# A change to a kernel

A Trainium2 kernel in raw Bass. Each change is traced through the code before it is run; then its result is given, and at the end why.

## The inputs

From the reference program:

~~~python
kernel_name = 'mk_seq_preln_d1_jaxref_r4_c6da50'
_drawn_inputs = setup_inputs
def setup_inputs(seed: int=0):
    np.random.seed(seed)
    _w = jnp.asarray
    def _L0_attn_setup():
        import jax, jax.numpy as jnp
        import numpy as np
        B, T, D = (4, 1024, 256)
        HD = 64
        H = D // HD
        C = 64
        key = jax.random.key(seed)
        k1, k2, k3 = jax.random.split(key, 3)
        out = jax.random.normal(k1, (B, T, D), jnp.float32)
        W_write = jax.random.normal(k2, (D, D), jnp.float32) * 0.03
        W_read = jax.random.normal(k3, (D, D), jnp.float32) * 0.03
        decay = jnp.full((H,), 4.6, jnp.float32)
        log_alpha = jnp.log(jnp.full((H,), 0.03, jnp.float32))
        return {'out': out, 'W_write': W_write, 'W_read': W_read, 'decay': decay, 'log_alpha': log_alpha}
    _L0_attn_in = _L0_attn_setup()
    def _L0_ffn_setup():
        import jax, jax.numpy as jnp
        import numpy as np
        NUM_EXPERTS = 8
        TOP_K = 2
        key = jax.random.key(seed)
        ks = jax.random.split(key, 6)
        B, S, D, F = (2, 512, 256, 1024)
        E = NUM_EXPERTS
        sd = 1.0 / np.sqrt(D)
        sf = 1.0 / np.sqrt(F)
        return {'x': jax.random.normal(ks[0], (B, S, D), dtype=jnp.float32), 'gate_w': jax.random.normal(ks[1], (E, D), dtype=jnp.float32) * sd, 'w1': jax.random.uniform(ks[2], (F, E, D), dtype=jnp.float32, minval=-sd, maxval=sd), 'b1': jax.random.uniform(ks[3], (E, F), dtype=jnp.float32, minval=-sd, maxval=sd), 'w2': jax.random.uniform(ks[4], (D, E, F), dtype=jnp.float32, minval=-sf, maxval=sf), 'b2': jax.random.uniform(ks[5], (E, D), dtype=jnp.float32, minval=-sf, maxval=sf)}
    _L0_ffn_in = _L0_ffn_setup()
    _d = {'L0_attn_out': _L0_attn_in['out'], 'L0_attn_W_write': _L0_attn_in['W_write'], 'L0_attn_W_read': _L0_attn_in['W_read'], 'L0_attn_decay': _L0_attn_in['decay'], 'L0_attn_log_alpha': _L0_attn_in['log_alpha'], 'L0_ffn_gate_w': _L0_ffn_in['gate_w'], 'L0_ffn_w1': _L0_ffn_in['w1'], 'L0_ffn_b1': _L0_ffn_in['b1'], 'L0_ffn_w2': _L0_ffn_in['w2'], 'L0_ffn_b2': _L0_ffn_in['b2']}
    _x0 = _d['L0_attn_out']
    _d['L0_attn_out'] = jax.random.normal(jax.random.fold_in(jax.random.key(seed), 1), (2, 2048, 256), dtype=_x0.dtype)
    del _x0
    return _d
def setup_inputs(seed=0):
    import zlib
    import numpy as np
    out = dict(_drawn_inputs(seed))
    spreads = {'L0_attn_decay': (4.599999904632568, 0.2), 'L0_attn_log_alpha': (-3.5065579414367676, 0.2)}
    factors = {'L0_ffn_b1': 8.0, 'L0_ffn_b2': 8.0}
    for name, (base, spread) in spreads.items():
        noise = np.random.default_rng([zlib.crc32(name.encode()), seed]).standard_normal(out[name].shape)
        drawn = base * np.exp(spread * noise) if base else spread * noise
        out[name] = jnp.asarray(drawn.astype(out[name].dtype))
    for name, factor in factors.items():
        out[name] = (out[name] * factor).astype(out[name].dtype)
    return out
~~~

## The kernel

This version passes the check below. Parts that the changes do not touch are left out, as marked.

~~~python
from contextlib import ExitStack
import numpy as np
import concourse.bass as bass
from concourse import mybir
F32 = mybir.dt.float32
F16 = mybir.dt.float16
BF16 = mybir.dt.bfloat16
I32 = mybir.dt.int32
U32 = mybir.dt.uint32
ALU = mybir.AluOpType
ACT = mybir.ActivationFunctionType
AX = mybir.AxisListType
P = 128
B, T, D = 2, 2048, 256
H, HD = 4, 64
E, F = 8, 1024
KD = D // P
# ... lines 18 to 29 left out
ROW = D + E + 1
# ... lines 31 to 56 left out
CONST = {}
# ... lines 58 to 61 left out
    CONST[_name] = (_at, _width)
    _at += _width
NCONST = _at
# ... lines 65 to 88 left out
def build(nc, x, w_write, w_read, decay, log_alpha, gate_w, experts, b1, b2, const, out):
    with ExitStack() as ctx:
        def sb(name, shape, dt=F32):
            return ctx.enter_context(nc.sbuf_tensor(name, shape, dt))
        def sem(name):
            return ctx.enter_context(nc.semaphore(name))
        sent = nc.dram_tensor("sent_rows", (E * CAP, ROW), F32, kind="Internal").ap()
        x_rows = x.rearrange("b t d -> (b t) d")
        weights = sb("weights", [P, (NPIECE + AHEAD) * PIECE])
        halves = weights[:].bitcast(F16)
        consts = sb("consts", [P, NCONST])
        def const_of(name, rows=P):
            a, w = CONST[name]
            return consts[0:rows, a:a + w]
        ident = const_of("ident")
        before = const_of("before")
        before16 = sb("before16", [P, P], BF16)
        ones16 = sb("ones16", [P, P], BF16)
        ww16 = sb("ww16", [P, 2, KD * D], F16)
        wwT16 = ww16[:].rearrange("p h (k d) -> p h k d", k=KD)
        wrT = sb("wrT", [P, KD, D])
        gateT = sb("gateT", [P, KD, E])
        gam = sb("gam", [P, H])
        lng = sb("lng", [P, H + KD])
        alphas = sb("alphas", [P, H + KD])
        decayM = sb("decayM", [P, 2, KD, P])
        decayQ = sb("decayQ", [P, KD, P])
        decayK = sb("decayK", [P, H])
        decayC = sb("decayC", [P, KD])
# ... lines 118 to 121 left out
        base = sb("base", [P, E])
        token_i = sb("token_i", [P, 2 * NCH], I32)
        pad = sb("pad", [P, 2, ROW])
        padrow_i = sb("padrow_i", [P, 2], I32)
# ... lines 126 to 129 left out
        zrow = compare[:, 0:2 * D]
        tab_i = sb("tab_i", [P, 2 * NT], I32)
# ... lines 132 to 146 left out
        xt = carve(2 * 2 * D).rearrange("p (s b d) -> p s b d", s=2, b=2)
        xn = carve(2 * 2 * D).rearrange("p (s b d) -> p s b d", s=2, b=2)
        xnT = carve(2 * 2 * KD * (P + 1)).bitcast(F16).rearrange("p (h s b k t) -> p h s b k t", h=2, s=2, b=2, k=KD)
        keys = carve(2 * 2 * D).rearrange("p (s b d) -> p s b d", s=2, b=2)
        queries = carve(2 * 2 * D).rearrange("p (s b k t) -> p s b k t", s=2, b=2, k=KD)
        vals = carve(2 * D).rearrange("p (b d) -> p b d", b=2)
        scores = carve(2 * H * P).rearrange("p (b s k t) -> p b s k t", b=2, s=2, k=KD)
        state = carve(B * KD * HD).rearrange("p (b k i) -> p b k i", b=2, k=KD)
        end_early = at[0]
        res = carve(4 * 2 * D)
        readsT = carve(2 * 2 * KD * (P + 1)).rearrange("p (s b k t) -> p s b k t", s=2, b=2, k=KD)
        xmT = carve(2 * D).rearrange("p (b k t) -> p b k t", b=2, k=KD)
# ... lines 159 to 164 stand in the diff
        turned = carve(2 * 2 * KD * TILE // 2).bitcast(F16).rearrange("p (s h k t) -> p s h k t", s=2, h=2, k=KD)
        b2_cur = carve(2 * D).rearrange("p (s d) -> p s d", s=2)
        act = carve(2 * 2 * TILE).rearrange("p (s w) -> p s w", s=2)
        h_hi = carve(4 * TILE).bitcast(F16).rearrange("p (s w) -> p s w", s=4)
        h_lo = carve(4 * TILE).bitcast(F16).rearrange("p (s w) -> p s w", s=4)
        yout = carve(4 * D).rearrange("p (s d) -> p s d", s=4)
# ... lines 171 to 180 left out
        stats1 = by_batch(small(B * 6))
        moments1 = by_batch(small(B * 2))
        rs1, shift1, gain1 = ([small(B) for _ in range(2)] for _ in range(3))
# ... lines 184 to 193 left out
        slot_i = small(ROWS * B * 2, I32).rearrange("p (s w) -> p s w", s=ROWS)
# ... lines 195 to 220 left out
        const_in = sem("const_in")
        decay_in = sem("decay_in")
        proj_in = sem("proj_in")
        read_in = sem("read_in")
        gate_in = sem("gate_in")
        setup_act = sem("setup_act")
# ... lines 227 to 232 stand in the diff
        zrow_out = sem("zrow_out")
        S = {n: sem(n) for n in (
            "stats1_done", "moments1_done", "ve1_done", "rs1_done", "shift1_done", "gain1_done", "xn_done", "xT_ps", "xT_done", "xcol_done", "xlo_done",
            "res_done", "keys_done", "queries_done", "val_ps", "val_done", "score_ps", "score_done",
# ... lines 237 to 241 left out
        early_done = sem("early_done")
        wide_done = sem("wide_done")
        half_done = sem("half_done")
        table_step = sem("table_step")
        pad_out = sem("pad_out")
        padrow_done = sem("padrow_done")
        pad_sent = sem("pad_sent")
        b2_in = [sem(f"b2_in{s}") for s in range(2)]
        tile_ld = [sem(f"tile_ld{s}") for s in range(4)]
        rows_ld = [sem(f"rows_ld{s}") for s in range(2)]
        S2 = {n: sem(n) for n in ("gate_done", "turned_done", "thi_done", "tlo_done", "prep_done", "h_ps", "act_done", "hhi_done", "hhi_act_done", "split_done", "l2_done", "ylow_done", "ybias_done",
                                  "yout_done", "last_ps")}
        added = sem("added")
        block = ctx.enter_context(nc.Block())
        def active(n, lag):
            return 0 <= n - lag < NCH
        def reached(eng, name, n):
            if n >= 0:
                eng.wait_ge(S[name], n + 1)
        def loaded(eng, slot_sem, n, par):
            if n >= 0:
                eng.wait_ge(slot_sem, (n - par) * 8 + 16)
# ... lines 264 to 273 left out
        def res_of(n):
            a = (n % 4) * (B * D)
            return res[:, a:a + B * D].rearrange("p (b d) -> p b d", b=B)
        def both(rows, n):
            return rows[0:B * T, :].rearrange("(b t) d -> t b d", b=B)[n * P:(n + 1) * P]
# ... lines 279 to 298 left out
        def _(sp):
            def load_x(n, par):
                reached(sp, "res_done", n - 2)
                reached(sp, "xn_done", n - 2)
                sp.dma_start(xt[:, par], both(x_rows, n)).then_inc(x_in[par], 16)
# ... lines 304 to 309 stand in the diff
            sp.dma_start(b1T[:], b1).then_inc(gate_in, 16)
            def load_piece(j):
                reached(sp, "wlo_done", j - 4)
                o = (j + AHEAD) * PIECE
# ... lines 314 to 320 stand in the diff
                        load_piece(j)
                if n == 3:
                    sp.wait_ge(setup_pool, 3)
                    sp.dma_start(out[TOK:TOK + TILE, :].rearrange("(p c) d -> p (c d)", c=2),
                                 zrow).then_inc(zrow_out, 16)
                if n == NCH + 1:
                    sp.wait_ge(early_done, 1)
                    for m in range(NCH - LAG - ROWS, NCH - LAG):
                        scattered(sp, m)
                    for name in ("res_done", "xT_ps"):
                        reached(sp, name, NCH - 1)
                    reached(sp, "keys_done", NCH - 2)
                    load_rows(0)
                    load_rows(1)
                if active(n, 3):
                    m = n - 3
                    reached(sp, "x1_done", m)
                    if active(n, 1):
                        reached(sp, "res_done", m + 2)
                    sp.dma_start(both(out, m), res_of(m)).then_inc(x1_out[1 - par], 16)
                if n >= PACED:
                    for j, passed in zip(splits(n + 1), ("score_ps", "read_ps", "read_ps")):
                        reached(sp, passed, n - 2)
                        load_piece(j)
            def load_rows(i):
                came(sp, "turned_done", i - 2)
                n = rows_of(i)
                r = sp.value_load(tile_row_i[0:1, i:i + 1], min_val=0, max_val=E * CAP - n)
                for q in range(NQ):
                    sp.dma_start(tile_rows[q * SQ:(q + 1) * SQ, i % 2, 0:n * KD].rearrange("j (g c) -> j g c", c=KD * SQ),
                                 sent[bass.ds(r, n), q * KD * SQ:(q + 1) * KD * SQ].rearrange("(g j) c -> j g c", j=SQ)
                                 ).then_inc(rows_ld[i % 2], 16)
                added_unit(sp, UNIT[i + 1] - 9)
                for c, u in enumerate(units(i)):
                    sp.dma_start(tile_in[:, u % 8], sent[bass.ds(r + c * P, P), D:ROW]).then_inc(tile_ld[i % 4], 16)
            def load_bias(i):
                came(sp, "ybias_done", UNIT[max(i - 1, 0)] - 1)
                e = sp.value_load(tile_exp_i[0:1, i:i + 1], min_val=0, max_val=E - 1)
                sp.dma_start(b2_cur[:, i % 2], b2[bass.ds(e, 1), :].to_broadcast([P, D])).then_inc(b2_in[i % 2], 16)
            stage_one(step, 0)
            step(NCH + 2)
            for name in ("val_ps", "score_ps"):
                reached(sp, name, NCH - 1)
            load_bias(0)
            for i in range(2, NT):
                if i == NE:
                    for e in range(E - 1):
                        sp.dma_start(sent[e * CAP:e * CAP + TILE, :].rearrange("(p c) w -> p (c w)", c=2),
                                     pad[:].rearrange("p c w -> p (c w)")).then_inc(pad_out, 16)
                    sp.wait_ge(wide_done, 1)
                    for m in range(NCH - ROWS, NCH):
                        scattered(sp, m)
                    sp.wait_ge(pad_out, 16 * (E - 1))
                    sp.wait_ge(pad_sent, 32)
                if i == NE + 1:
                    sp.wait_ge(half_done, 1)
# ... lines 377 to 380 left out
        def _(pool):
            pool.memset(minus_half[:], -0.5).then_inc(setup_pool, 1)
            pool.memset(zcol[:], 0.0)
            pool.memset(state[:], 0.0)
            last = pool.memset(readsT[:, 0, :, :, 0:1], 0.0)
            last.then_inc(setup_pool, 1)
# ... lines 387 to 394 stand in the diff
                        (3, moments2, ve2, rs2, shift2, "moments2_done", "ve2_done", "rs2_done", "shift2_done",
                         "xm_done", 0)):
                    if active(n, lag):
# ... lines 398 to 400 left out
                        pool.tensor_scalar(ve, moments[:, :, 1], EPS, None, ALU.add)
                        pool.tensor_scalar(shift, moments[:, :, 0], -1.0, None, ALU.mult).then_inc(S[mid], 1)
# ... lines 403 to 405 left out
                        pool.tensor_tensor(shift, shift, rs, ALU.mult).then_inc(S[last], 1)
                if active(n, 5):
# ... lines 408 to 410 left out
                    for b in range(B):
                        for k in range(2):
                            at_bk = slot_i[:, m % ROWS, 2 * b + k:2 * b + k + 1]
                            pool.indirect_dma_start(
# ... lines 415 to 422 stand in the diff
                            out=sent, out_offset=bass.IndirectOffsetOnAxis(ap=padrow_i[:, c:c + 1], axis=0),
                            in_=pad[:, c, :], in_offset=None).then_inc(pad_sent, 16)
            stage_one(step, 0)
            def add(i):
# ... lines 427 to 434 left out
                for u in units(i):
                    came(pool, "ybias_done", u)
                    at_u = tile_in[:, u % 8, E:E + 1].bitcast(I32)
# ... lines 438 to 448 left out
        def _(a):
            for src, dst in ((decay, gam), (log_alpha, alphas)):
                a.dma_start(dst[:, 0:H], src.rearrange("(a h) -> a h", a=1).to_broadcast([P, H])).then_inc(decay_in, 16)
            a.wait_ge(decay_in, 32)
            a.activation(gam[:], gam[:], ACT.Exp, scale=-1.0).then_inc(setup_act, 1)
            a.wait_ge(setup_dve, 3)
            a.activation(lng[:, 0:H], gam[:], ACT.Ln).then_inc(setup_act, 1)
# ... lines 456 to 466 stand in the diff
                                        bias=alphas[:, h:h + 1])
                last.then_inc(setup_act, 1)
            def split_high(j):
                a.wait_ge(w_in[j % 4], 16 * (j // 4 + 1))
                reached(a, "wlo_done", j - AHEAD)
                a.activation(halves[:, j * 2 * PIECE:j * 2 * PIECE + PIECE], weights[:, (j + AHEAD) * PIECE:(j + AHEAD + 1) * PIECE],
                             ACT.Copy, scale=WSCALE).then_inc(S["whi_done"], 1)
# ... lines 474 to 485 left out
            def exponential(m):
                reached(a, "shifted_done", m)
                a.activation(shifted, shifted, ACT.Exp).then_inc(S["exp_done"], 1)
            def late_exponential():
                reached(a, "shifted_done", NCH - 1)
                a.activation(late_shifted[:], late_shifted[:], ACT.Exp).then_inc(S["exp_done"], 2)
            def ready_gelu():
                a.activation(warm[:], zcol[:, 0], ACT.Gelu_apprx_tanh)
# ... lines 494 to 500 stand in the diff
                                        bias=shift2[:, b:b + 1])
                last.then_inc(S["xm_done"], 1)
            def chunk_keys(m):
                s = m % 2
                reached(a, "xn_done", m)
                reached(a, "state_ps", m - 2)
                for h in range(H):
                    d = slice(h * HD, (h + 1) * HD)
                    last = a.activation(keys[:, s, :, d], xn[:, s, :, d], ACT.Copy,
                                        scale=decayK[:, h:h + 1])
                last.then_inc(S["keys_done"], 1)
            def chunk_values(m):
# ... lines 513 to 515 left out
                a.activation(vals, ps_val, ACT.Copy, scale=1.0 / WSCALE).then_inc(S["val_done"], 1)
            def chunk_normalise(m):
                s = m % 2
                reached(a, "shift1_done", m)
# ... lines 520 to 526 stand in the diff
            def reads_high(m):
                s = m % 2
                reached(a, "read_ps", m)
# ... lines 530 to 542 left out
            def last_column(m):
# ... lines 544 to 547 left out
                for k in range(KD):
                    src = zcol[:, 0:B] if m == NCH else ps_xT_of(m)[:, :, k, 0:1]
                    a.activation(queries[:, s, :, k, P - 1:P], src, ACT.Copy, scale=decayQ[:, k, P - 1:P])
                src = zcol[:] if m == NCH else ps_xT_of(m)[:, :, :, 0:1].rearrange("p b k t -> p (b k) t")
                a.activation(xnT[:, 0, s, :, :, P:P + 1].rearrange("p b k t -> p (b k) t"), src,
# ... lines 553 to 562 stand in the diff
                if 1 < n <= NCH + 1:
                    last_column(n - 1)
                if active(n, 1):
# ... lines 566 to 568 left out
                if active(n, 1):
                    chunk_residual(n - 1)
                if active(n, 5):
                    exponential(n - 5)
                if 1 <= n < NCH:
                    chunk_keys(n - 1)
                for j in splits(n)[1:2] if len(splits(n)) > 2 else ():
                    split_high(j)
                if active(n, 2):
                    chunk_values(n - 2)
                if active(n, 4):
# ... lines 580 to 582 left out
                if active(n, 0):
# ... lines 584 to 586 left out
                if active(n, 3):
                    normalise(n - 3)
                if n == NCH + 1:
# ... lines 590 to 606 stand in the diff
                came(a, "h_ps", g)
                if g == GROUP[i]:
                    came(a, "prep_done", i)
# ... lines 610 to 615 left out
                for m in range(per):
                    mm = per * (g - GROUP[i]) + m
                    last = a.activation(act[:, g % 2, m * n:(m + 1) * n], ps_h[:, g % 2, m * n:(m + 1) * n],
                                        ACT.Gelu_apprx_tanh, scale=1.0 / WSCALE, bias=b1_cur[:, i % 2, mm:mm + 1])
                last.then_inc(S2["act_done"], 1)
            def gated_bias(i):
# ... lines 622 to 624 left out
                for u in units(i):
                    a.activation(yout[:, u % 4], b2_cur[:, i % 2], ACT.Copy,
                                 scale=gate_cur[:, u % 8:u % 8 + 1]).then_inc(S2["yout_done"], 1)
# ... lines 628 to 656 left out
        def _(v):
            v.memset(ones16[:], 1.0).then_inc(setup_dve, 1)
            def split_low(j):
                reached(v, "whi_done", j)
                v.scalar_tensor_tensor(out=halves[:, j * 2 * PIECE + PIECE:(j + 1) * 2 * PIECE],
                                       in0=weights[:, (j + AHEAD) * PIECE:(j + AHEAD + 1) * PIECE], scalar=WSCALE,
                                       in1=halves[:, j * 2 * PIECE:j * 2 * PIECE + PIECE], op0=ALU.mult,
                                       op1=ALU.subtract).then_inc(S["wlo_done"], 1)
            def moments(n):
                reached(v, "stats1_done", n)
                reached(v, "ve1_done", n - 1)
                for b in range(B):
                    last = v.bn_aggr(moments1[:, b], stats1[:, b])
                last.then_inc(S["moments1_done"], 1)
# ... lines 671 to 681 left out
            def choose(m):
                reached(v, "top_at_done", m)
                v.tensor_tensor(pick[:], const_of("experts").unsqueeze(1).unsqueeze(1).to_broadcast([P, B, 2, E]),
# ... lines 685 to 689 left out
            def weigh_gates(m):
# ... lines 691 to 693 left out
                v.tensor_tensor(masked, shifted, mask[:], ALU.mult).then_inc(S["masked_done"], 1)
            def late_place(m):
                reached(v, "rank_ps", m)
                reached(v, "base_done", m - 1)
                v.tensor_tensor(slots, ps_rank, base[:].unsqueeze(1).to_broadcast([P, B, E]),
                                ALU.add).then_inc(S["slots_done"], 1)
                scattered(v, m - ROWS)
                v.tensor_copy(row[:, m % ROWS, :, ROW - 1].bitcast(I32),
                              token_i[:, 2 * m:2 * m + 2]).then_inc(S["token_done"], 1)
                reached(v, "slots_done", m)
                v.tensor_tensor(base[:], ps_total, base[:], ALU.add).then_inc(S["base_done"], 1)
                v.tensor_tensor(picked[:], pick[:], slots.unsqueeze(2).to_broadcast([P, B, 2, E]),
                                ALU.mult).then_inc(S["picked_done"], 1)
# ... lines 707 to 710 left out
            def late_gates():
# ... lines 712 to 716 left out
                v.tensor_tensor(late_masked[:], by_chunk, late_mask[:], ALU.mult).then_inc(S["masked_done"], 2)
# ... lines 718 to 721 left out
                for m in (LATE, NCH - 1):
                    scattered(v, m - ROWS)
                    c = m - LATE
                    v.tensor_tensor(row[:, m % ROWS, :, D:D + E], late_masked[:, c],
                                    late_rsum[:, c * B:(c + 1) * B].unsqueeze(2).to_broadcast([P, B, E]),
                                    ALU.mult).then_inc(S["gates_done"], 1)
# ... lines 728 to 733 stand in the diff
                v.reciprocal(rsum, esum).then_inc(S["rsum_done"], 1)
                reached(v, "slots_done", m)
                v.tensor_tensor(base[:], ps_total, base[:], ALU.add).then_inc(S["base_done"], 1)
                v.tensor_tensor(picked[:], pick[:], slots.unsqueeze(2).to_broadcast([P, B, 2, E]),
                                ALU.mult).then_inc(S["picked_done"], 1)
# ... lines 739 to 741 left out
                v.tensor_tensor(row[:, m % ROWS, :, D:D + E], masked, rsum.unsqueeze(2).to_broadcast([P, B, E]),
                                ALU.mult).then_inc(S["gates_done"], 1)
                v.tensor_copy(row[:, m % ROWS, :, ROW - 1].bitcast(I32),
                              token_i[:, 2 * m:2 * m + 2]).then_inc(S["token_done"], 1)
# ... lines 746 to 749 left out
            def residual(m):
                reached(v, "proj_ps", m)
                reached(v, "res_done", m)
                v.tensor_tensor(res_of(m), ps_proj, res_of(m), ALU.add).then_inc(S["x1_done"], 1)
            def residual_stats(m):
                reached(v, "moments2_done", m - 1)
                reached(v, "x1_done", m)
                for b in range(B):
                    last = v.bn_stats(stats2[:, b], res_of(m)[:, b])
# ... lines 759 to 767 left out
                reached(v, "top_at_done", m - 1)
                v.tensor_copy(logit, ps_logit).then_inc(S["logit_done"], 1)
# ... lines 770 to 778 stand in the diff
                reached(v, "read_ps", m)
                reached(v, "state_done", m - 1)
                for k in range(KD):
                    last = v.scalar_tensor_tensor(out=state[:, :, k], in0=state[:, :, k], scalar=decayC[:, k:k + 1],
                                                  in1=ps_state[:, :, k], op0=ALU.mult, op1=ALU.add)
# ... lines 784 to 798 left out
            def weigh_scores(m):
                reached(v, "score_ps", m)
                reached(v, "read_ps", m - 1)
                for b in range(B):
                    last = v.tensor_tensor(scores[:, b].rearrange("p s k t -> p s (k t)"), ps_score[:, :, b],
                                           decayM[:].rearrange("p s k t -> p s (k t)"), ALU.mult)
                last.then_inc(S["score_done"], 1)
# ... lines 806 to 812 stand in the diff
                                           decayQ[:, :, 0:P - 1], ALU.mult)
                last.then_inc(S["queries_done"], 1)
            def step(n):
                if n == NCH:
                    early_count()
                if active(n, 0):
                    chunk_stats(n)
                if active(n, 5):
                    largest(n - 5)
                if active(n, 3):
                    carry(n - 3)
                if active(n, 0):
                    moments(n)
                if active(n, 5):
                    choose(n - 5)
                if active(n, 1):
# ... lines 829 to 833 left out
                if active(n, 1):
                    chunk_queries(n - 1)
                if active(n, 3):
# ... lines 837 to 839 left out
                if active(n, 3):
                    residual_stats(n - 3)
                if active(n, 5):
                    weigh_gates(n - 5)
                if active(n, 3):
# ... lines 845 to 847 left out
                if active(n, 2):
                    weigh_scores(n - 2)
                if active(n, 5):
                    place(n - 5)
                if active(n, 4):
# ... lines 853 to 867 left out
            def count_full(rows, steps, n):
                c3 = cmp[:, 0:E * n].rearrange("p (e j) -> p e j", e=E)
                link(v.tensor_tensor(c3, rows.unsqueeze(2).to_broadcast([P, E, n]),
                                     const_of(steps).unsqueeze(1).to_broadcast([P, E, n]), ALU.is_gt))
# ... lines 872 to 880 left out
                link(v.scalar_tensor_tensor(out=spare, in0=base[:], scalar=float(1 - TILE), in1=const_of("region"),
                                            op0=ALU.add, op1=ALU.subtract))
# ... lines 883 to 902 left out
                v.scalar_tensor_tensor(out=firsts, in0=firsts, scalar=float(TILE), in1=const_of("region"),
                                       op0=ALU.mult, op1=ALU.add)
# ... lines 905 to 977 left out
            def prepare(i):
# ... lines 979 to 993 left out
                for u in units(i):
                    last = v.tensor_scalar(gate_scaled[:, u % 8:u % 8 + 1], gate_cur[:, u % 8:u % 8 + 1], 1.0 / WSCALE,
                                           None, ALU.mult)
# ... lines 997 to 1018 left out
            def finish(i):
                came(v, "yout_done", UNIT[i + 1] - 1)
                came(v, "l2_done", GROUP[i + 1] - 1)
                for u in units(i):
                    v.scalar_tensor_tensor(out=yout[:, u % 4], in0=ps_y[u % 4][:, 1],
                                           scalar=gate_scaled[:, u % 8:u % 8 + 1], in1=yout[:, u % 4], op0=ALU.mult,
                                           op1=ALU.add).then_inc(S2["ylow_done"], 1)
                for u in units(i):
                    came(v, "ylow_done", u)
                    v.scalar_tensor_tensor(out=yout[:, u % 4], in0=ps_y[u % 4][:, 0],
                                           scalar=gate_scaled[:, u % 8:u % 8 + 1], in1=yout[:, u % 4], op0=ALU.mult,
                                           op1=ALU.add).then_inc(S2["ybias_done"], 1)
            def finish_last():
                came(v, "yout_done", UNIT[NT] - 1)
                for c, u in enumerate(units(NT - 1)):
                    v.wait_ge(S2["last_ps"], c + 1)
                    for part, signal in ((1, "ylow_done"), (0, "ybias_done")):
                        if part == 0:
                            came(v, "ylow_done", u)
                        v.scalar_tensor_tensor(out=yout[:, u % 4], in0=ps_y[u % 4][:, part],
                                               scalar=gate_scaled[:, u % 8:u % 8 + 1], in1=yout[:, u % 4], op0=ALU.mult,
                                               op1=ALU.add).then_inc(S2[signal], 1)
            def forget():
                v.wait_ge(setup_act, 1)
                v.tensor_scalar(gam[:], gam[:], 1.0, None, ALU.add).then_inc(setup_dve, 1)
                v.wait_ge(setup_dve, 2)
                v.reciprocal(gam[:], gam[:]).then_inc(setup_dve, 1)
            def spread_heads():
                for got, table in ((1, alphas), (2, lng)):
                    v.wait_ge(setup_act, got)
                    for side in range(2):
# ... lines 1050 to 1066 stand in the diff
                for b in range(B):
# ... lines 1068 to 1081 stand in the diff
            def projections_low():
# ... lines 1083 to 1095 stand in the diff
            chunk_stats(1)
# ... lines 1097 to 1114 stand in the diff
                split_low(j)
            stage_one(step, 3)
            m = NCH - 3
# ... lines 1118 to 1189 left out
        def _(pe):
            three = [(k, x, w) for k in range(KD) for x, w in HIGH_LOW]
            def keep_warm(times):
                for _ in range(times):
                    pe.matmul(psum[:, 6, 0:P], ones16[:], ones16[:], start=True, stop=True)
# ... lines 1195 to 1219 left out
                        last = pe.matmul(ps_logit[:, b], xmT[:, b, k], gateT[:, k], start=(k == 0),
                                         stop=(k == KD - 1))
                last.then_inc(S["logit_ps"], 1)
# ... lines 1223 to 1229 stand in the diff
                pe.matmul(ps_rank, before16[:], mask_of(m), start=True, stop=True)
                pe.matmul(ps_rank[:, 1], ones16[:], mask_of(m)[:, 0], start=False, stop=True, skip_group_check=True)
                pe.matmul(ps_total, ones16[:], mask_of(m)[:, 0], start=True, stop=False)
                pe.matmul(ps_total, ones16[:], mask_of(m)[:, 1], start=False, stop=True).then_inc(S["rank_ps"], 1)
            def turn_chunk(m):
# ... lines 1235 to 1238 left out
                for b in range(B):
                    for k in range(KD):
                        last = pe.transpose(ps_xT_of(m)[:, b, k], xn[:, s, b, k * P:(k + 1) * P], ident)
                last.then_inc(S["xT_ps"], 1)
            def weigh(m):
# ... lines 1244 to 1246 left out
                for b in range(B):
                    for side in range(2):
                        d = slice(side * HD, (side + 1) * HD)
                        for k in range(KD):
                            for at, (x, y) in enumerate(HIGH_LOW):
                                last = pe.matmul(ps_score[:, side, b, k * P:(k + 1) * P],
# ... lines 1253 to 1255 left out
            def values(m):
# ... lines 1257 to 1259 left out
                if m == 0:
                    pe.wait_ge(setup_dve, 9)
# ... lines 1262 to 1266 left out
            def reads(m):
# ... lines 1268 to 1271 left out
                if m == 0:
                    pe.wait_ge(setup_pool, 2)
                reached(pe, "score_done", m)
                reached(pe, "read_done", m - 1)
                for b in range(B):
                    for k in range(KD):
                        for side in range(2):
                            h = 2 * k + side
                            pe.matmul(ps_read[side * HD:(side + 1) * HD, b, k], vals[:, b, h * HD:(h + 1) * HD],
                                      scores[:, b, side, k], start=(b == 0 and k == 0), stop=True,
                                      skip_group_check=True)
                for b in range(B):
                    for k in range(KD):
                        for side in range(2):
                            d = slice(side * HD, (side + 1) * HD)
# ... lines 1287 to 1289 left out
            def states(m):
# ... lines 1291 to 1294 left out
                for b in range(B):
                    for h in range(H):
# ... lines 1297 to 1300 left out
            def step(n):
                if active(n, 1):
                    turn_chunk(n - 1)
                if active(n, 3):
                    project(n - 3)
                if active(n, 4):
                    turn_normed(n - 4)
                if active(n, 2):
                    values(n - 2)
                if active(n, 2):
                    weigh(n - 2)
                if active(n, 5):
# ... lines 1313 to 1315 left out
                if active(n, 4):
                    score_experts(n - 4)
# ... lines 1318 to 1328 stand in the diff
            states(0)
            stage_one(step, 3)
            def w1_of(e, k, lo, m):
                return halves[:, bass.ds(e * EW + ((2 * k + lo) * PIECE + m * P), P)]
            def w2_of(e, m):
                both_halves = halves[:, bass.ds(e * EW + (2 * (2 + m // 4) * PIECE + m % 4 * D), 2 * PIECE)]
                return both_halves.rearrange("p (l c) -> p l c", l=2)[:, :, 0:D]
# ... lines 1336 to 1449 left out
~~~

## The check

Each version is built for the chip and then run in the instruction-level simulator with its race detector on. The run must end, and the outputs must be finite and agree with the reference within bounds. A version can fail by a data race, a semaphore race, a deadlock, NaN or inf, wrong values, a read of memory that it has not written, or a refusal by the build. The simulator fills memory that was never written with NaN and refuses most reads of bytes that still belong to an earlier tile.

## Change 1, to the kernel above

~~~diff
--- before.py
+++ after.py
@@ -159,6 +159,8 @@
         row_words = carve(ROWS * 2 * ROW)
         row = row_words.rearrange("p (s b w) -> p s b w", s=ROWS, b=2)
         ww_words = row_words[:, 0:KD * D]
+        third_x = row_words[:, 4 * ROW:4 * ROW + 2 * D].rearrange("p (b d) -> p b d", b=2)
+        x_of = lambda m: third_x if m == 2 else xt[:, m % 2]
         end_one = at[0]
         at[0] = 0
         tile_rows = carve(2 * 4 * TILE // 2).rearrange("p (s w) -> p s w", s=2)
@@ -227,6 +229,10 @@
         setup_dve = sem("setup_dve")
         setup_pool = sem("setup_pool")
         x_in = [sem(f"x_in{s}") for s in range(2)]
+        third_in = sem("third_in")
+        decay_masked = sem("decay_masked")
+        casts_done = sem("casts_done")
+        first_gain = sem("first_gain")
         w_in = [sem(f"w_in{s}") for s in range(4)]
         row_out = [sem(f"row_out{s}") for s in range(ROWS)]
         x1_out = [sem(f"x1_out{s}") for s in range(2)]
@@ -304,6 +310,7 @@
             load_x(0, 0)
             load_x(1, 1)
             sp.dma_start(consts[:], const).then_inc(const_in, 16)
+            sp.dma_start(third_x, both(x_rows, 2)).then_inc(third_in, 16)
             sp.dma_start(ww_words, w_write.rearrange("p k d -> p (k d)")).then_inc(proj_in, 16)
             sp.dma_start(wrT[:], w_read).then_inc(read_in, 16)
             sp.dma_start(gateT[:], gate_w).then_inc(gate_in, 16)
@@ -314,7 +321,7 @@
                 sp.dma_start(weights[:, o:o + PIECE], experts[j]).then_inc(w_in[j % 4], 16)
             def step(n):
                 par = n % 2
-                if active(n + 1, 0) and n > 0:
+                if active(n + 1, 0) and n > 1:
                     load_x(n + 1, 1 - par)
                 if n < PACED:
                     for j in splits(n + 1):
@@ -387,8 +394,34 @@
             pool.memset(zrow, 0.0).then_inc(setup_pool, 1)
             pool.memset(pad[:], 0.0).then_inc(setup_pool, 1)
             pool.wait_ge(setup_pool, 1)
+            def mask_decay():
+                pool.wait_ge(const_in, 16)
+                pool.wait_ge(setup_act, 4)
+                for side in range(2):
+                    for k in range(KD):
+                        pool.tensor_tensor(decayM[:, side, k, :], decayM[:, side, k, :], before,
+                                           ALU.mult).then_inc(decay_masked, 1)
+            def first_residual(m):
+                s = m % 2
+                pool.tensor_scalar(gain1[s], rs1[s], 1.0, None, ALU.add).then_inc(first_gain, 1)
+                pool.wait_ge(first_gain, m + 1)
+                for b in range(B):
+                    last = pool.tensor_scalar(res_of(m)[:, b], xt[:, s, b], gain1[s][:, b:b + 1], shift1[s][:, b:b + 1],
+                                              ALU.mult, ALU.add)
+                last.then_inc(S["res_done"], 1)
+            def casts():
+                pool.tensor_copy(base[:], const_of("region")).then_inc(casts_done, 1)
+                pool.tensor_copy(token_i[:], const_of("token")).then_inc(casts_done, 1)
+                pool.tensor_copy(before16[:], before).then_inc(casts_done, 1)
+                pool.wait_ge(setup_pool, 4)
+                for c in range(2):
+                    a0 = CONST["padtoken"][0] + c
+                    pool.tensor_copy(pad[:, c, ROW - 1:ROW].bitcast(I32), consts[:, a0:a0 + 1]).then_inc(casts_done, 1)
+                pool.tensor_copy(padrow_i[:], const_of("padrow")).then_inc(padrow_done, 1)
             def step(n):
                 par = n % 2
+                if n == 2:
+                    first_residual(0)
                 for lag, moments, ve, rs, shift, got, mid, end, last, used, ago in (
                         (0, moments1, ve1, rs1[par], shift1[par], "moments1_done", "ve1_done", "rs1_done",
                          "shift1_done", "res_done", 1),
@@ -415,8 +448,10 @@
                                 out=sent, out_offset=bass.IndirectOffsetOnAxis(ap=at_bk, axis=0),
                                 in_=row[:, m % ROWS, b, :], in_offset=None).then_inc(row_out[m % ROWS], 16)
                 if n == 2:
-                    pool.wait_ge(setup_pool, 4)
-                    pool.wait_ge(setup_dve, 14)
+                    mask_decay()
+                    first_residual(1)
+                    casts()
+                    pool.wait_ge(casts_done, 5)
                     pool.wait_ge(padrow_done, 1)
                     for c in range(2):
                         pool.indirect_dma_start(
@@ -456,11 +491,12 @@
             a.wait_ge(setup_act, 2)
             a.wait_ge(const_in, 16)
             a.activation(decayK[:], lng[:, 0:H], ACT.Exp, scale=const_of("left")).then_inc(setup_act, 1)
-            a.wait_ge(setup_dve, 7)
-            for k in range(KD):
-                a.activation(decayQ[:, k, :], const_of("index"), ACT.Exp, scale=lng[:, H + k:H + k + 1],
-                             bias=alphas[:, H + k:H + k + 1]).then_inc(setup_act, 1)
-            a.activation(decayC[:], lng[:, H:H + KD], ACT.Exp, scale=float(P)).then_inc(setup_act, 1)
+            def fades():
+                a.wait_ge(setup_dve, 7)
+                for k in range(KD):
+                    a.activation(decayQ[:, k, :], const_of("index"), ACT.Exp, scale=lng[:, H + k:H + k + 1],
+                                 bias=alphas[:, H + k:H + k + 1]).then_inc(setup_act, 1)
+                a.activation(decayC[:], lng[:, H:H + KD], ACT.Exp, scale=float(P)).then_inc(setup_act, 1)
             def decay_table():
                 for h in range(H):
                     last = a.activation(decayM[:, h % 2, h // 2, :], const_of("gap"), ACT.Exp, scale=lng[:, h:h + 1],
@@ -494,7 +530,7 @@
             def normalise(m):
                 reached(a, "shift2_done", m)
                 if m < 2:
-                    a.wait_ge(setup_dve, 14)
+                    a.wait_ge(setup_dve, 9)
                 scattered(a, m - ROWS)
                 for b in range(B):
                     last = a.activation(row[:, m % ROWS, b, 0:D], res_of(m)[:, b], ACT.Identity, scale=rs2[:, b:b + 1],
@@ -520,7 +556,7 @@
                 reached(a, "keys_done", m - 2)
                 reached(a, "xT_ps", m - 2)
                 for b in range(B):
-                    last = a.activation(xn[:, s, b], xt[:, s, b], ACT.Identity, scale=rs1[s][:, b:b + 1],
+                    last = a.activation(xn[:, s, b], x_of(m)[:, b], ACT.Identity, scale=rs1[s][:, b:b + 1],
                                         bias=shift1[s][:, b:b + 1])
                 last.then_inc(S["xn_done"], 1)
                 a.activation(gain1[s], rs1[s], ACT.Copy, bias=1.0).then_inc(S["gain1_done"], 1)
@@ -553,10 +589,12 @@
                              ACT.Copy).then_inc(S["xcol_done"], 1)
             def chunk_residual(m):
                 s = m % 2
-                reached(a, "gain1_done", m)
+                reached(a, "gain1_done", m - 2)
+                if m == 2:
+                    reached(a, "res_done", 1)
                 loaded(a, x1_out[s], m - 4, s)
                 for b in range(B):
-                    last = a.activation(res_of(m)[:, b], xt[:, s, b], ACT.Identity, scale=gain1[s][:, b:b + 1],
+                    last = a.activation(res_of(m)[:, b], x_of(m)[:, b], ACT.Identity, scale=gain1[s][:, b:b + 1],
                                         bias=shift1[s][:, b:b + 1])
                 last.then_inc(S["res_done"], 1)
             def step(n):
@@ -590,17 +628,18 @@
                     exponential(NCH - 3)
                 if active(n, 2):
                     reads_high(n - 2)
+            decay_table()
             chunk_high(0)
             chunk_high(1)
-            a.wait_ge(setup_act, 6)
+            fades()
+            a.wait_ge(setup_act, 7)
             last_column(1)
-            decay_table()
             chunk_keys(0)
             chunk_values(0)
             chunk_normalise(2)
-            chunk_keys(1)
             split_high(0)
             reads_high(0)
+            chunk_keys(1)
             stage_one(step, 3)
             def gelu(g):
                 i = GROUP_TILE[g]
@@ -728,6 +767,8 @@
             def place(m):
                 reached(v, "rank_ps", m)
                 reached(v, "base_done", m - 1)
+                if m == 0:
+                    v.wait_ge(casts_done, 2)
                 v.tensor_tensor(slots, ps_rank, base[:].unsqueeze(1).to_broadcast([P, B, E]),
                                 ALU.add).then_inc(S["slots_done"], 1)
                 reached(v, "esum_done", m)
@@ -770,9 +811,12 @@
             def chunk_stats(m):
                 s = m % 2
                 reached(v, "moments1_done", m - 1)
-                loaded(v, x_in[s], m, s)
-                for b in range(B):
-                    last = v.bn_stats(stats1[:, b], xt[:, s, b])
+                if m == 2:
+                    v.wait_ge(third_in, 16)
+                else:
+                    v.wait_ge(x_in[s], 16 * (m // 2 + 1 - (m > 2 and s == 0)))
+                for b in range(B):
+                    last = v.bn_stats(stats1[:, b], x_of(m)[:, b])
                 last.then_inc(S["stats1_done"], 1)
             def carry(m):
                 reached(v, "state_ps", m)
@@ -806,7 +850,7 @@
             def chunk_queries(m):
                 s = m % 2
                 if m == 0:
-                    v.wait_ge(setup_act, 6)
+                    v.wait_ge(setup_act, 7)
                 reached(v, "read_ps", m - 2)
                 for b in range(B):
                     last = v.tensor_tensor(queries[:, s, b, :, 0:P - 1], ps_xT_of(m)[:, b, :, 1:P],
@@ -1050,17 +1094,6 @@
                         rows = slice(side * HD, (side + 1) * HD)
                         v.tensor_copy(table[rows, H:H + KD],
                                       table[rows, 0:H].rearrange("p (k s) -> p k s", s=2)[:, :, side]).then_inc(setup_dve, 1)
-            def casts():
-                v.wait_ge(const_in, 16)
-                v.tensor_copy(base[:], const_of("region")).then_inc(setup_dve, 1)
-                v.tensor_copy(token_i[:], const_of("token")).then_inc(setup_dve, 1)
-                v.tensor_copy(before16[:], before).then_inc(setup_dve, 1)
-                v.wait_ge(setup_pool, 4)
-                for c in range(2):
-                    a0 = CONST["padtoken"][0] + c
-                    v.tensor_copy(pad[:, c, ROW - 1:ROW].bitcast(I32), consts[:, a0:a0 + 1]).then_inc(setup_dve, 1)
-                v.tensor_copy(padrow_i[:], const_of("padrow")).then_inc(padrow_done, 1)
-                v.wait_ge(setup_dve, 14)
             def first_normalise(m):
                 s = m % 2
                 reached(v, "shift1_done", m)
@@ -1068,14 +1101,6 @@
                     last = v.tensor_scalar(xn[:, s, b], xt[:, s, b], rs1[s][:, b:b + 1], shift1[s][:, b:b + 1],
                                            ALU.mult, ALU.add)
                 last.then_inc(S["xn_done"], 1)
-            def first_residual(m):
-                s = m % 2
-                v.tensor_scalar(gain1[s], rs1[s], 1.0, None, ALU.add).then_inc(S["gain1_done"], 1)
-                reached(v, "gain1_done", m)
-                for b in range(B):
-                    last = v.tensor_scalar(res_of(m)[:, b], xt[:, s, b], gain1[s][:, b:b + 1], shift1[s][:, b:b + 1],
-                                           ALU.mult, ALU.add)
-                last.then_inc(S["res_done"], 1)
             def projections_high():
                 v.wait_ge(proj_in, 16)
                 v.tensor_scalar(ww16[:, 0], ww_words, WSCALE, None, ALU.mult).then_inc(setup_dve, 1)
@@ -1083,13 +1108,6 @@
                 v.wait_ge(setup_dve, 8)
                 v.scalar_tensor_tensor(out=ww16[:, 1], in0=ww_words, scalar=WSCALE, in1=ww16[:, 0], op0=ALU.mult,
                                        op1=ALU.subtract).then_inc(setup_dve, 1)
-            def mask_decay():
-                v.wait_ge(setup_act, 7)
-                for side in range(2):
-                    for k in range(KD):
-                        v.tensor_tensor(decayM[:, side, k, :], decayM[:, side, k, :], before,
-                                        ALU.mult).then_inc(setup_dve, 1)
-                v.wait_ge(setup_dve, 18)
             chunk_stats(0)
             moments(0)
             forget()
@@ -1097,18 +1115,15 @@
             moments(1)
             first_normalise(0)
             spread_heads()
-            first_residual(0)
+            chunk_stats(2)
             first_normalise(1)
+            moments(2)
             chunk_low(0)
-            first_residual(1)
             projections_high()
             chunk_low(1)
             projections_low()
-            casts()
-            chunk_stats(2)
-            moments(2)
             chunk_queries(0)
-            mask_decay()
+            v.wait_ge(decay_masked, 4)
             weigh_scores(0)
             chunk_queries(1)
             for j in splits(2):
@@ -1223,7 +1238,7 @@
             def rank(m):
                 reached(pe, "mask_done", m)
                 if m == 0:
-                    pe.wait_ge(setup_dve, 18)
+                    pe.wait_ge(casts_done, 3)
                 reached(pe, "x1_done", min(m + 2, NCH - 1))
                 if m > NCH - LAG:
                     reached(pe, "base_done", m - 1)
@@ -1318,11 +1333,12 @@
                 if active(n, 2):
                     reads(n - 2)
             pe.wait_ge(setup_dve, 1)
-            keep_warm(96)
+            keep_warm(86)
             pe.wait_ge(const_in, 16)
             turn_chunk(0)
+            keep_warm(12)
             turn_chunk(1)
-            keep_warm(30)
+            keep_warm(16)
             weigh(0)
             values(0)
             reads(0)
~~~

### Trace

**Step 1. Hunks in order.**
1. `third_x`, 512 words of `row_words` from 4*ROW; `x_of(m)` selects it for m == 2.
2. Semaphores `third_in`, `decay_masked`, `casts_done`, `first_gain`.
3. SP: a DMA into `third_x`.
4. SP: `load_x(2)` is dropped (`n > 1`).
5. Pool: `mask_decay`, `first_residual`, `casts` arrive; `first_residual(0)` heads step 2.
6. Pool step 2: `mask_decay`, `first_residual(1)`, `casts`, then waits on `casts_done` and `padrow_done`.
7. ACT: `fades()` wraps decayQ and decayC.
8. `normalise` waits `setup_dve` 9, not 14.
9. `chunk_normalise` reads `x_of`.
10. `chunk_residual`: `gain1_done` index m - 2, plus a `res_done` wait at m == 2.
11. ACT prologue: `decay_table` first, `fades` after `chunk_high(1)`, `chunk_keys(1)` last.
12. `place(0)` waits `casts_done` 2.
13. `chunk_stats`: new counts.
14. `chunk_queries(0)` waits `setup_act` 7.
15. DVE: three helpers removed, prologue reordered.
16. `rank(0)` waits `casts_done` 3.
17. PE: `keep_warm` 86, 12, 16.

**Step 2. Bytes of `third_x`.** ROW = 265, so `third_x` covers words 1060 to 1571. `ww_words` covers 0 to 511, so they are disjoint. Row slot 2 is words 1060 to 1589. Readers are `chunk_stats(2)`, `chunk_normalise(2)` and `chunk_residual(2)`. The first slot 2 writer on ACT is `normalise(2)` in step 5, while `chunk_residual(2)` runs in ACT step 3; the `shift2_done` wait in `normalise(2)` comes after DVE's `residual(2)`, which waits for the `res_done` of ACT's last read. On DVE, gates and token of m = 2 come in step 7, after `residual(2)`, whose `reached(v, "res_done", m)` needs ACT's last read. The shape [P, 2, 256] matches `both(x_rows, 2)`. The reads are ordered after the load by `v.wait_ge(third_in, 16)`, then `moments1_done`, then `shift1_done`.

**Step 3. Do the `x_in` counts match?** Slot 0 receives m = 0, 4, 6: 16, 32, 48. The formula gives m = 0: 16; m = 4: 16*(3-1) = 32; m = 6: 48. Slot 1 receives 1, 3, 5: 16, 32, 48, and m = 3 gives 16*2 = 32. At NCH - 1 = 15 it gives 128 for eight loads. `load_x(4)` waits for `res_done` 3 and `xn_done` 3, so no two loads share a semaphore in flight. `load_x(3)` waits for `res_done` 2, the Pool read of xt[:, 1].

**Step 4. `setup_dve` after the removals.** The memset gives 1, `forget` 3, `spread_heads` (2 tables by 2 sides) 7, the projections 8 and 9. Nothing printed now waits above 9. `normalise(0)` overwrites `ww_words`, whose last reader is `projections_low`, the increment to 9. That is exactly the new wait.

**Step 5. `setup_act` renumbered.** gam 1, Ln 2, decayK 3, decay_table 4, decayQ 5 and 6, decayC 7. `mask_decay` waits 4, which is the table. `chunk_queries(0)` waits 7, after decayQ; `carry` reads decayC later on the same engine. Can `decay_table` race with `spread_heads`? The table reads columns 0:H of `lng` and `alphas`; the copies write H:H+KD. Disjoint. Its inputs are covered by `a.wait_ge(setup_act, 2)`, `const_in` and `decay_in`.

**Step 6. Who now protects rs1[0] and shift1[0]?** Before, `res_done` 0 came from DVE after `first_normalise(0)`. Now Pool posts it itself, so that edge no longer covers DVE's reads. Pool step 2 still needs `moments1_done` 2. DVE issues `first_normalise(0)`, `chunk_stats(2)`, `first_normalise(1)`, `moments(2)`, so the third increment follows both reads on a strict FIFO. For rs1[1], Pool step 3 needs `moments1_done` 3, later still. The WAR is held.
The guard line itself is left out; with (`res_done`, 1) and (`xm_done`, 0) it can only mean index m - 1 - ago in the passing code, hence `res_done` 0 at n = 2, just posted by `first_residual(0)`. At n = 3 it is `res_done` 1, posted in step 2.

**Step 7. Pool's own read after write.** `first_residual` reads gain1, waited by `first_gain` m + 1, and shift1, with no `shift1_done` wait. The Trainium skill's GPSIMD page warns that consecutive Pool instructions do not synchronise the cores. Here each core reads only its own partitions' scalars, and the waited gain instruction follows the shift instruction in every core's order. Its completion on all eight cores covers the shift write. The gain instruction reads rs1, already an input of the shift product. xt is covered through `moments1_done`.

**Step 8. gain1 and its count.** ACT now posts `gain1_done` first at m = 2, so index m - 2 waits for m - 1: m = 2 gives 1, m = 3 gives 2, m = 15 gives 14. Can ACT overwrite gain1[0] while Pool reads it? `chunk_normalise(2)` waits for `shift1_done` 3, posted after `first_residual(0)`; `chunk_normalise(3)` likewise follows `first_residual(1)`.

**Step 9. `res_done` with two producers.** Pool posts 1 and 2, ACT posts 3 onwards. `reached(a, "res_done", 1)` puts ACT's third increment after Pool's two. No wait for 1 or 2 can be met by ACT. `residual(0)` and `residual(1)` on DVE therefore read finished data.

**Step 10. Casts on Pool.** Three copies plus two pad words make `casts_done` 5. `mask_decay` already waited `const_in`; `setup_pool` 4 is the pad memset. `place(0)` needs base and token: 2. `rank(0)` needs before16: 3. All operands are SBUF, legal for GpSimd. DVE lost its `const_in` wait: does `choose` read consts uncovered? `v.wait_ge(decay_masked, 4)` carries the wait made by Pool. The same wait orders decayM for `weigh_scores`.

**Step 11. Cycles?** DVE reaches `moments(2)` needing only `setup_act` 2, `third_in` and Pool steps 0 and 1. Pool passes step 2 with that and `setup_act` 4, issued before any PE-dependent ACT work. `chunk_high(0)` and `(1)` need xn 0 and 1, which DVE makes first; `fades` needs 7, already posted. ACT then does `last_column(1)`, `chunk_keys(0)`, `chunk_values(0)` (setup_dve 9), `chunk_normalise(2)`, and `reads_high(0)`, which needs `score_done` 0 and so `decay_masked`. None of these needs keys 1. `chunk_keys(1)` still precedes `chunk_normalise(3)`, which overwrites xn[:, 1]. The chain drains.

**Step 12. PE.** The earlier `keep_warm(30)` already wrote bank 6 after both transposes, so neither transpose's data lives there; 12 more between them touch nothing new. Ones16 is ready by `setup_dve` 1.

**Step 13. Weighing.** Every count matches and no printed wait lost its increment. The riskiest new access is Pool's rewrite of rs1[0] and shift1[0] while DVE normalises chunk 0; it is closed by `moments1_done`, posted by `moments(2)` after both `first_normalise` calls. The remaining doubt is left-out lines that might wait on renumbered semaphores. The forecast is a pass.

Verdict before the run: it passes the check (chance of passing: 84 in 100).

### Result

The version passed the check. It also gave the right result on a Trainium2 chip.

## Why change 1 passed

A near version failed with a semaphore race:

~~~text
SemaphoreRace: Activation (I-3785) increments semaphore 129:gain1_done from 2 to 3 and is not ordered after Pool (I-2860)'s wait for it >= 2, which can be met by Pool (I-2858) (incremented it to 2) and also by this update: on hardware the wait may pass after either.
~~~

From that version to this one:

~~~diff
--- before.py
+++ after.py
@@ -233,4 +233,5 @@
         decay_masked = sem("decay_masked")
         casts_done = sem("casts_done")
+        first_gain = sem("first_gain")
         w_in = [sem(f"w_in{s}") for s in range(4)]
         row_out = [sem(f"row_out{s}") for s in range(ROWS)]
@@ -403,6 +404,6 @@
             def first_residual(m):
                 s = m % 2
-                pool.tensor_scalar(gain1[s], rs1[s], 1.0, None, ALU.add).then_inc(S["gain1_done"], 1)
-                reached(pool, "gain1_done", m)
+                pool.tensor_scalar(gain1[s], rs1[s], 1.0, None, ALU.add).then_inc(first_gain, 1)
+                pool.wait_ge(first_gain, m + 1)
                 for b in range(B):
                     last = pool.tensor_scalar(res_of(m)[:, b], xt[:, s, b], gain1[s][:, b:b + 1], shift1[s][:, b:b + 1],
@@ -589,5 +590,7 @@
             def chunk_residual(m):
                 s = m % 2
-                reached(a, "gain1_done", m)
+                reached(a, "gain1_done", m - 2)
+                if m == 2:
+                    reached(a, "res_done", 1)
                 loaded(a, x1_out[s], m - 4, s)
                 for b in range(B):
~~~

The fragile place is the hand-over of gain and residual work from Pool (chunks 0 and 1) to ACT (chunk 2 on). In Pool's step 2 the order is `first_residual(0)`, the shift for chunk 2 that posts `shift1_done` 3, `mask_decay()`, then `first_residual(1)`. ACT's `chunk_normalise(2)` waits for that `shift1_done`, so it can run before `first_residual(1)`.

In the near version both engines incremented `gain1_done`, and Pool waited on it for 2. The message names ACT's increment from 2 to 3 as not ordered after Pool's wait for >= 2. The rule, from the message: another engine's update that could also meet a wait must be ordered after it or after the increments meant to meet it; here it was ordered after neither. Here Pool uses `.then_inc(first_gain, 1)` and `pool.wait_ge(first_gain, m + 1)`, so `gain1_done` is ACT's alone and its wait becomes `m - 2`.

`res_done` still has two producers. `reached(a, "res_done", 1)` puts ACT's first increment after Pool's two.

In the kernel before the change DVE issued `first_residual(1)`, including its `gain1_done` wait, before `moments(2)`. `shift1_done` 3, and hence ACT's increment, came after that wait.

The trace in hindsight. The forecast was right. Steps 8 and 9 decided it: `gain1_done` recounted to ACT alone (1, 2, up to 14), and `res_done` ordered by the new ACT wait. Neither asked what sharing `gain1_done` would have done; step 13 ranked the `rs1` rewrite as riskiest instead.

Step 11 is false in "needing only `setup_act` 2, `third_in` and Pool steps 0 and 1": DVE also waits for `x_in` 16 on both slots. Those loads wait on nothing of this chain, so its conclusion stands.

Step 6 guessed the left-out guard's index. Step 13's doubt about left-out waits on renumbered semaphores is settled for this check by the pass; the correct chip result was reported separately.

To carry over. When the first trips of a loop's work move to another engine, list every semaphore that both engines then increment, and for each wait on it check that the other engine's increment is ordered after that wait or after the increments meant to meet it. Check this anew if the move places the work after a signal that releases the other engine.
